# A change to a kernel

A Trainium2 kernel in raw Bass. Each change is traced through the code before it is run; then its result is given, and at the end why.

## The inputs

The reference program's inputs, by name, type and shape:

~~~text
L0_attn_x: float32 [4, 512, 128]
L0_attn_Wq: float32 [128, 1024]
L0_attn_Wk: float32 [128, 1024]
L0_attn_Wv: float32 [128, 1024]
L0_attn_Wo: float32 [1024, 128]
L0_attn_bo: float32 [128]
L0_ffn_gate_w: float32 [128, 8]
L0_ffn_gate_b: float32 [8]
L0_ffn_W1: float32 [8, 128, 512]
L0_ffn_b1: float32 [8, 512]
L0_ffn_W2: float32 [8, 512, 128]
L0_ffn_b2: float32 [8, 128]
L0_c: float32 [4, 128]
L0_wmod: float32 [128, 768]
L1_attn_Wq: float32 [128, 128]
L1_attn_bq: float32 [128]
L1_attn_Wkd: float32 [128, 64]
L1_attn_bkd: float32 [64]
L1_attn_Wku: float32 [32, 256]
L1_attn_bku: float32 [256]
L1_attn_Wo: float32 [128, 128]
L1_attn_bo: float32 [128]
L1_ffn_gate_w: float32 [8, 128]
L1_ffn_w1: float32 [8, 448, 128]
L1_ffn_w2: float32 [8, 128, 448]
L1_ffn_w3: float32 [8, 448, 128]
L1_c: float32 [4, 128]
L1_wmod: float32 [128, 768]
L2_attn_norm_w: float32 [128]
L2_attn_W_in: float32 [128, 192]
L2_attn_b_in: float32 [192]
L2_attn_W_x: float32 [64, 64]
L2_attn_b_x: float32 [64]
L2_attn_W_dt: float32 [64, 64]
L2_attn_b_dt: float32 [64]
L2_attn_W_out: float32 [64, 128]
L2_attn_b_out: float32 [128]
L2_ffn_gate_w: float32 [15, 128]
L2_ffn_fc1_w: float32 [15, 256, 128]
L2_ffn_fc1_b: float32 [15, 256]
L2_ffn_geglu_mult: float32 [15, 128]
L2_ffn_fc2_w: float32 [15, 128, 128]
L2_ffn_fc2_b: float32 [15, 128]
L2_ffn_s_fc1_w: float32 [512, 128]
L2_ffn_s_fc1_b: float32 [512]
L2_ffn_s_geglu_mult: float32 [256]
L2_ffn_s_fc2_w: float32 [128, 256]
L2_ffn_s_fc2_b: float32 [128]
L2_c: float32 [4, 128]
L2_wmod: float32 [128, 768]
L3_attn_Wq: float32 [128, 1024]
L3_attn_Wk: float32 [128, 1024]
L3_attn_Wv: float32 [128, 1024]
L3_attn_Wo: float32 [1024, 128]
L3_attn_bo: float32 [128]
L3_ffn_rms_w: float32 [128]
L3_ffn_gate_w: float32 [64, 128]
L3_ffn_w13: float32 [64, 128, 128]
L3_ffn_w2: float32 [64, 64, 128]
L3_ffn_sw_gate: float32 [128, 64]
L3_ffn_sw_up: float32 [128, 64]
L3_ffn_sw_down: float32 [64, 128]
L3_c: float32 [4, 128]
L3_wmod: float32 [128, 768]
~~~

## The kernel

This version passes the check below. Parts that the changes do not touch are left out, as marked.

~~~python
from contextlib import ExitStack, contextmanager
import concourse.bass as bass
from concourse import mybir
import numpy as np
ALU = mybir.AluOpType
ACT = mybir.ActivationFunctionType
F32 = mybir.dt.float32
F32R = mybir.dt.float32r
BF16 = mybir.dt.bfloat16
I32 = mybir.dt.int32
U32 = mybir.dt.uint32
AX_X = mybir.AxisListType.X
P = 128
B = 4
S = 512
Q = S // P
NT = B * Q
T = B * S
# ... lines 19 to 23 left out
PV_COLS = 96
NEG = -1.0e30
class Signal:
    def __init__(self, sem):
        self.sem = sem
        self.base = 0
    def __call__(self, n):
        return self.sem, self.base + n
# ... lines 32 to 36 left out
def signal(core, name):
    if name not in core.signals:
        core.signals[name] = Signal(core.ctx.enter_context(core.nc.semaphore(name)))
    return core.signals[name]
def stage_ends(core, **totals):
    for name, total in totals.items():
        core.signals[name].base += total
# ... lines 44 to 47 left out
def setup(core, x, ct, wmod):
    nc = core.nc
    sb = lambda name, shape, dt=F32: core.ctx.enter_context(nc.sbuf_tensor(name, shape, dt))
    core.x = sb("x_tok", [P, NT, P])
    core.h = sb("h_feat", [P, T])
# ... lines 53 to 58 stand in the diff
    core.scale = sb("scale", [P, LAYERS, 2, B])
    core.gate = sb("gate", [P, LAYERS, 2, B, P])
    core.g_rows = nc.dram_tensor("g_rows", [17, T], F32).ap()
    core.zeros = sb("zeros", [P, 1024])
    core.slots_in = nc.dram_tensor("slots_in", [L3_SLOTS, P], F32).ap()
# ... lines 64 to 70 stand in the diff
    with ExitStack() as ctx:
        tmp = lambda name, shape, dt=F32: ctx.enter_context(nc.sbuf_tensor(name, shape, dt))
        w_sb = tmp("wmod_sb", [P, LAYERS, 6, P])
# ... lines 74 to 80 left out
        with nc.Block() as block:
            @block.sync
            def _(sp):
# ... lines 84 to 90 stand in the diff
                                 core.zeros[:]).then_inc(zeroed.sem, 16)
                sp.wait_ge(*x_loaded(16))
            @block.gpsimd
            def _(pool):
                pool.memset(core.zeros[:], 0.0).then_inc(consts.sem, 1)
                for m in (core.ident, core.ident_bf, core.mask):
# ... lines 97 to 103 stand in the diff
                pool.affine_select(out=core.mask[:], in_=core.mask[:], compare_op=ALU.is_ge, fill=NEG, base=0,
                                   pattern=[[-1, P]], channel_multiplier=1).then_inc(consts.sem, 1)
            @block.scalar
            def _(act):
                act.wait_ge(*loaded(32))
                act.activation(sc[:], c_sb[:], ACT.Silu).then_inc(silu_c.sem, 1)
                for n, (l, k) in enumerate(rows):
                    if n % 2:
                        act.wait_ge(*gate_psum(n + 1))
                        act.copy(core.gate[:, l, k], gate_ps[:, n % 4]).then_inc(by_act.sem, 1)
            @block.tensor
            def _(pe):
                pe.wait_ge(*silu_c(1))
                pe.wait_ge(*loaded(32))
                for j, part in enumerate((2, 5, 0, 1, 3, 4)):
# ... lines 119 to 123 left out
                pe.wait_ge(*consts(CONSTS))
                for n, (l, k) in enumerate(rows):
                    if n >= 4:
                        pe.wait_ge(*(by_act if n % 2 else by_dve)((n - 4) // 2 + 1))
                    for b in range(B):
                        mm = pe.matmul(gate_ps[:, n % 4, b, :], gate_f[:, k, l, b:b + 1].broadcast_to([P, P]),
                                       core.ident[:], start=True, stop=True)
                    mm.then_inc(gate_psum.sem, 1)
            @block.vector
            def _(dve):
# ... lines 134 to 144 left out
                for half in range(2):
                    dve.tensor_copy(core.shift[:, :, half, :], mod_ps[:, 2 + 2 * half]).then_inc(mod_free.sem, 1)
                    dve.tensor_scalar(core.scale[:, :, half, :], mod_ps[:, 3 + 2 * half], 1.0, None,
                                      ALU.add).then_inc(mod_free.sem, 1)
                for n, (l, k) in enumerate(rows):
# ... lines 150 to 152 left out
    stage_ends(core, loaded=32, x_loaded=16, consts=CONSTS, silu_c=1, mod_psum=1, mod_free=4, gate_step=4, gate_psum=2 * LAYERS,
               gate_by_act=LAYERS, gate_by_dve=LAYERS)
def layer_norm(core, layer, half):
    nc = core.nc
    stats, aggr, var, std, rstd, shift, xn_dve, xn_act, tr, done = (signal(core, n) for n in (
        "ln_stats", "ln_aggr", "ln_var", "ln_std", "ln_rstd", "ln_shift", "ln_normed_dve", "ln_normed_act",
        "ln_transposed", "ln_h"))
    with ExitStack() as ctx:
        tmp = lambda name, shape, dt=F32: ctx.enter_context(nc.sbuf_tensor(f"{name}_{layer}{half}", shape, dt))
# ... lines 162 to 168 left out
        ps = ctx.enter_context(nc.psum_tensor(f"ln_ps_{layer}{half}", [P, 2, S], F32))
        tiles = lambda b: range(Q * b, Q * b + Q)
        all_tiles = lambda b: slice(Q * b, Q * b + Q)
        by_dve, by_act = lambda b: tiles(b)[:Q // 2], lambda b: tiles(b)[Q // 2:]
        with nc.Block() as block:
            @block.vector
            def _(dve):
                def statistics(b):
                    for t in tiles(b):
                        last = dve.bn_stats(st[:, t, :], core.x[:, t, :])
                    last.then_inc(stats.sem, 1)
                def variance(b):
                    dve.wait_ge(*stats(b + 1))
                    for t in tiles(b):
# ... lines 183 to 206 left out
            def _(act):
# ... lines 208 to 216 left out
                def modulate(b):
                    act.wait_ge(*tr(b + 1))
                    act.activation(core.h[:, b * S:(b + 1) * S], ps[:, b % 2, :], ACT.Identity,
                                   bias=core.shift[:, layer, half, b:b + 1],
                                   scale=core.scale[:, layer, half, b:b + 1]).then_inc(done.sem, 1)
# ... lines 222 to 230 left out
            def _(pe):
                for b in range(B):
# ... lines 233 to 236 left out
                    for q in range(Q):
                        mm = pe.transpose(ps[:, b % 2, q * P:(q + 1) * P], xm[:, Q * b + q, :], core.ident[:])
                    mm.then_inc(tr.sem, 1)
    stage_ends(core, ln_stats=B, ln_aggr=B, ln_var=B, ln_std=B, ln_rstd=B, ln_shift=B, ln_normed_dve=B,
               ln_normed_act=B, ln_transposed=B, ln_h=B)
def v_width(dv):
    return HEADS * (dv + 1) + PV_COLS - (dv + 1)
def values(core, name, source, w, bias, width):
    nc = core.nc
    loaded, vps, va, vd, v_ones = (signal(core, n) for n in ("loaded", "v_psum", "v_by_act", "v_by_dve", "v_ones"))
    w_cleared = signal(core, "w_cleared")
# ... lines 248 to 253 left out
    with ExitStack() as ctx:
# ... lines 255 to 257 left out
        heads = cols // dv
        head_columns = lambda tiles, h, n: v[:, tiles, h * (dv + 1):(h + n) * (dv + 1)]\
            .rearrange("p t (h e) -> p t h e", e=dv + 1)
        def out_of(t, c):
            return head_columns(slice(t, t + per), c * heads, heads)[:, :, :, 0:dv]
        with nc.Block() as block:
            @block.gpsimd
            def _(pool):
                if bias is not None:
                    pool.memset(w_sb[:], 0.0).then_inc(w_cleared.sem, 1)
                pool.memset(head_columns(slice(0, NT), 0, HEADS)[:, :, :, dv], 1.0).then_inc(v_ones.sem, 1)
# ... lines 269 to 277 left out
            def _(pe):
                pe.wait_ge(*loaded(16 if bias is None else 32))
                for n, (t, c) in enumerate(jobs):
# ... lines 281 to 288 left out
            def _(act):
                for n, (t, c) in enumerate(jobs):
# ... lines 291 to 295 left out
            def _(dve):
                for n, (t, c) in enumerate(jobs):
# ... lines 298 to 301 left out
    stage_ends(core, loaded=16 if bias is None else 32, v_psum=len(jobs), v_by_act=len(jobs) // 2,
             v_by_dve=len(jobs) // 2, v_ones=2,
             w_cleared=0 if bias is None else 1)
def values_by_parts(core, name, w, width):
    nc = core.nc
    loaded, vps, va, vd, v_ones, w_high, w_split, h_high, h_split = (signal(core, n) for n in (
# ... lines 308 to 310 left out
    with ExitStack() as ctx:
        tmp = lambda n, dt=F32: ctx.enter_context(nc.sbuf_tensor(f"{n}_{name}", [P, width], dt))
        w_sb, w_hi, w_lo = tmp("wv"), tmp("wv_high", F32R), tmp("wv_low", F32R)
        ps = ctx.enter_context(nc.psum_tensor(f"v_ps_{name}", [P, 4, C], F32))
        heads = C // dv
        head_columns = lambda t, h, n: v[:, t, h * (dv + 1):(h + n) * (dv + 1)]\
            .rearrange("p (h e) -> p h e", e=dv + 1)
        out_of = lambda t, c: head_columns(t, c * heads, heads)[:, :, 0:dv]
        bank = lambda n: ps[:, n % 4, :].rearrange("p (h c) -> p h c", c=dv)
        columns = lambda c: slice(c * C, (c + 1) * C)
        tokens = lambda b: slice(b * S, (b + 1) * S)
        with nc.Block() as block:
# ... lines 323 to 331 left out
            def _(pe):
                for n, (t, c) in enumerate(jobs):
# ... lines 334 to 339 left out
                    at = slice(t * P, (t + 1) * P)
# ... lines 341 to 343 left out
            def _(act):
                def high(b):
                    act.copy(core.h_hi[:, tokens(b)], core.h[:, tokens(b)]).then_inc(h_high.sem, 1)
                high(0)
                act.wait_ge(*loaded(16))
                for c in range(width // C):
                    act.copy(w_hi[:, columns(c)], w_sb[:, columns(c)]).then_inc(w_high.sem, 1)
                for n, (t, c) in enumerate(jobs):
# ... lines 352 to 357 left out
            def _(dve):
# ... lines 359 to 367 left out
                for n, (t, c) in enumerate(jobs):
# ... lines 369 to 373 left out
    stage_ends(core, loaded=16, v_psum=len(jobs), v_by_act=len(jobs) // 2, v_by_dve=len(jobs) // 2, v_ones=2,
               w1_high=width // C, w1_split=width // C, h_high=B, h_split=B)
def attention(core, layer, groups, dv, causal, k_source, wq, wk, wo, bo, q_bias=None, k_bias=None, minus=None,
              q_scale=1.0, k_scale=1.0):
    nc = core.nc
    hpg = HEADS // groups
    Q_STEP = 4
    hv = hpg * dv
    split8 = minus is not None
    KK = wk.shape[1]
    NG = B * groups
    (loaded, out_scaled, x_biased, q_full, k_full, q_plain, k_plain, q_high, k_high, q_made, k_made, s_full,
     neg_max, diag_made, probs_full, probs, o_full, sums_inverse, ctx_ready, ctx_t_full, ctx_turned, y_full, x_added,
     q_cleared) = (signal(core, n) for n in (
         "loaded", "out_scaled", "x_biased", "q_full", "k_full", "q_plain", "k_plain", "q_high", "k_high", "q_made",
         "k_made", "s_full", "neg_max", "diag_made", "probs_full", "probs", "o_full", "sums_inverse", "ctx_ready",
         "ctx_t_full", "ctx_turned", "y_full", "x_added", "q_cleared"))
# ... lines 391 to 397 stand in the diff
        tmp = lambda name, shape, dt=F32: ctx.enter_context(nc.sbuf_tensor(f"{name}_{layer}", shape, dt))
        psum = lambda name, shape: ctx.enter_context(nc.psum_tensor(f"{name}_{layer}", shape, F32))
        wq_s = tmp("wq_slot", [P, 2, P])
        wk_s = tmp("wk_slot", [P, 2, P])
        if not split8:
            w_hi, w_lo = tmp("w_high", [P, 2, 2, P], F32R), tmp("w_low", [P, 2, 2, P], F32R)
        if split8:
# ... lines 405 to 410 left out
        bo_sb = tmp("bo_sb", [P, P])
        bog = tmp("bo_gated", [P, B, P])
# ... lines 413 to 422 stand in the diff
        ctx_t = tmp("ctx_t", [P, S])
        s_ps = psum("s_ps", [P, 2, S])
        p_ps = psum("p_ps", [P, 2, S])
        o_ps = psum("o_ps", [P, 2, Q, P])
        turn_ps = psum("turn_ps", [P, S])
# ... lines 428 to 430 left out
        tile_of = lambda i: Q - 1 - i if split8 else i
        keys = lambda i: (i + 1) * P if causal else S
# ... lines 433 to 438 stand in the diff
            def _(sp):
                sp.dma_start(wo_sb[:], wo.rearrange("g f n -> f g n")).then_inc(loaded.sem, 16)
                sp.dma_start(bo_sb[:], bo.broadcast_to([P, P])).then_inc(loaded.sem, 16)
                if split8:
# ... lines 443 to 448 left out
                if KK < P:
                    sp.wait_ge(*rows_cleared(1))
                load(0, 0)
                load(1, 1)
                with sp.Fori(1, NG // 2) as i:
                    for s in range(2):
                        sp.wait_ge(*(k_full if split8 else w_split)(2 * (i - 1) + s + 1))
                        load(2 * i + s, s)
            @block.gpsimd
            def _(pool):
                def split(g, s):
# ... lines 460 to 462 left out
                    for m, w in enumerate((wq_s, wk_s)):
# ... lines 464 to 466 left out
                    for m, w in enumerate((wq_s, wk_s)):
                        last = pool.tensor_tensor(w_lo[:, s, m, :], w[:, s, :], w_hi[:, s, m, :].bitcast(F32),
                                                  ALU.subtract)
                    last.then_inc(w_split.sem, 1)
# ... lines 471 to 476 stand in the diff
                if hv < P:
                    pool.memset(ctx_t[:], 0.0).then_inc(rows_cleared.sem, 1)
                    pool.memset(wog[:], 0.0).then_inc(rows_cleared.sem, 1)
                    pool.wait_ge(*rows_cleared(clears))
                pool.wait_ge(*loaded(loads))
                for b in range(B):
                    pool.tensor_tensor(wog[0:hv, b], wo_sb[:],
                                       core.gate[0:hv, layer, 0, b, :].unsqueeze(1).broadcast_to([hv, groups, P]),
# ... lines 485 to 489 left out
                for b in range(B):
                    xb = core.x[:, Q * b:Q * b + Q, :]
                    pool.tensor_tensor(xb, xb, bog[:, b, :].unsqueeze(1).broadcast_to([P, Q, P]), ALU.add)\
                        .then_inc(x_biased.sem, 1)
                if causal or not split8:
                    def select(g, h, i):
                        n = (g * hpg + h) * Q + i
                        pool.wait_ge(*probs(n + 1))
                        own = pt[:, h % 2, i, i * P:(i + 1) * P]
                        pool.tensor_tensor(tick[:, h * Q + i:h * Q + i + 1], core.zeros[:, 0:1], core.zeros[:, 0:1], ALU.add)
                        pool.affine_select(out=own, in_=own, compare_op=ALU.is_ge, fill=0.0, base=0, pattern=[[1, P]],
                                           channel_multiplier=-1).then_inc(masked.sem, 1)
                    def window(g, s, last=False):
                        if not split8 and not last:
                            split(g + 2, s)
                        if causal:
# ... lines 506 to 508 left out
                    with pool.Fori(0, NG // 2 - 1) as i:
                        window(2 * i, 0)
                        window(2 * i + 1, 1)
                    window(NG - 2, 0, last=True)
                    window(NG - 1, 1, last=True)
            @block.tensor
            def _(pe):
                def project(out, m, w, source, g, s):
                    tokens = bass.ds(batch(g) * S, S)
                    if split8:
# ... lines 519 to 521 left out
                def project_q(g, s, turned):
                    pe.wait_ge(*(wslot[s](32 * (g // 2) + 32) if split8 else w_split(g + 1)))
                    if turned is not None:
                        pe.wait_ge(*turned)
                    project(turn_ps[:], 0, wq_s, core.h, g, s).then_inc(q_full.sem, 1)
# ... lines 527 to 530 left out
                def scores(g, s, h, i):
                    n = (g * hpg + h) * Q + i
                    if i == 0:
                        pe.wait_ge(*q_made(g * hpg + h + 1))
                        pe.wait_ge(*(k_made(g + 1) if split8 else k_high(g * hpg + h + 1)))
                    if not (among_first(g, h, 1) and i < 2):
                        pe.wait_ge(*neg_max(n - 1))
                    q = tile_of(i)
                    mm = pe.matmul(s_ps[:, i % 2, 0:keys(q)], q_st[:, s, h, q * P:(q + 1) * P],
                                   k_a[:, s, h % k_heads, 0:keys(q)], start=True, stop=True)
                    if causal:
# ... lines 542 to 544 left out
                def scores_t(g, s, h, i):
                    j = g * hpg + h
                    if not (among_first(g, h, 1) and i < 2):
                        pe.wait_ge(*probs(j * Q + i - 1))
# ... lines 549 to 563 stand in the diff
                    if i == 0 and not among_first(g, h, 2):
                        pe.wait_ge(*ctx_ready(j - 1))
                    last = i if causal else Q - 1
                    for c in range(last + 1):
                        mm = pe.matmul(o_ps[:, h % 2, i, 0:PV_COLS], pt[:, h % 2, c, i * P:(i + 1) * P],
                                       core.v[:, batch(g) * Q + c,
                                              bass.ds((in_batch(g) * hpg + h) * (dv + 1), PV_COLS)],
                                       start=c == 0, stop=c == last)
                    if i == Q - 1:
                        mm.then_inc(o_full.sem, 1)
                def turn_ctx(g, s, left):
                    pe.wait_ge(*left)
                    pe.wait_ge(*ctx_ready((g + 1) * hpg))
                    for q in range(Q):
                        mm = pe.transpose(turn_ps[0:hv, q * P:(q + 1) * P],
                                          ctx_sb[:, s, q].rearrange("p h e -> p (h e)"), core.ident[:])
                    mm.then_inc(ctx_t_full.sem, 1)
                def project_out(g, left):
                    pe.wait_ge(*left)
                    pe.wait_ge(*ctx_turned(g + 1))
                    for q in range(Q):
                        mm = pe.matmul(add_ps[:, q * P:(q + 1) * P], ctx_t[:, q * P:(q + 1) * P],
                                       wog[:, batch(g), in_batch(g), :], start=True, stop=True)
                    mm.then_inc(y_full.sem, 1)
                def window(g, s, turned, added, first=False, out=True):
# ... lines 589 to 607 stand in the diff
                                project_k(g + 1, 1 - s, added)
                project_q(0, 0, None)
                project_k(0, 0, None)
                window(0, 0, q_made(hpg), k_made(k_heads), first=True, out=False)
                window(1, 1, q_made(2 * hpg), k_made(2 * k_heads), out=False)
                pe.wait_ge(*out_scaled(2 * B))
                with pe.Fori(1, NG // 2 - 1) as i:
                    for s in range(2):
                        g = 2 * i + s
# ... lines 617 to 622 stand in the diff
                turn_ctx(NG - 2, 0, ctx_turned(NG - 2))
                for i in range(Q):
                    times_v(NG - 1, hpg - 1, i)
                project_out(NG - 2, x_added(NG - 2))
                turn_ctx(NG - 1, 1, ctx_turned(NG - 1))
                project_out(NG - 1, x_added(NG - 1))
            @block.scalar
            def _(act):
                def high_of_q(g, s, h):
                    if h == 0:
                        act.wait_ge(*q_full(g + 1))
                    if split8 and h == 0:
                        act.activation(q_f[:], turn_ps[:], ACT.Identity, scale=q_scale,
                                       bias=qb_s[:, bass.ds(in_batch(g), 1)]).then_inc(q_plain.sem, 1)
# ... lines 637 to 642 stand in the diff
                        act.wait_ge(*k_full(g + 1))
                    if split8 and h == 0:
                        act.activation(k_f[:], add_ps[:], ACT.Identity, scale=k_scale,
                                       bias=kb_s[:, bass.ds(in_batch(g), 1)]).then_inc(k_plain.sem, 1)
                        act.wait_ge(*k_plain(g + 1))
                        act.copy(k_h[:], k_f[:]).then_inc(k_high.sem, 1)
                    elif not split8:
# ... lines 650 to 658 stand in the diff
                    act.activation(pt[:, h % 2, i, seen_by(i)], p_ps[:, i % 2, seen_by(i)], ACT.Exp)\
                        .then_inc(probs.sem, 1)
                def copy_ctx(g):
                    act.wait_ge(*ctx_t_full(g + 1))
                    act.copy(ctx_t[0:hv, :], turn_ps[0:hv, :]).then_inc(ctx_turned.sem, 1)
                def window(g, s, first=False, out=True, last=False):
# ... lines 665 to 672 stand in the diff
                                exps(g, h - 1, i)
                            elif not first:
                                exps(g - 1, hpg - 1, i)
                            if step - Q_STEP in (1, 2) and not last:
                                high_of_q(g + 1, 1 - s, step - Q_STEP - 1)
                            if step - Q_STEP in (2, 3) and not last:
# ... lines 679 to 692 stand in the diff
                    window(2 * i, 0)
                    window(2 * i + 1, 1)
                window(NG - 2, 0)
                window(NG - 1, 1, last=True)
                for i in range(Q):
                    exps(NG - 1, hpg - 1, i)
                copy_ctx(NG - 2)
                copy_ctx(NG - 1)
            @block.vector
            def _(dve):
                def low_of_q(g, s, h):
                    if split8:
                        dve.wait_ge(*q_high(g + 1))
                        r = slice(h * 32, h * 32 + 32)
                        dve.scalar_tensor_tensor(q_st[r, s, h, :], q_h[r, :].bitcast(F32), minus_s[r, 0:1], q_f[r, :],
                                                 ALU.mult, ALU.add).then_inc(q_made.sem, 1)
                    else:
                        dve.wait_ge(*q_high(g * hpg + h + 1))
                        dve.scalar_tensor_tensor(q_st[other(h), s, h, :], turn_ps[half(h), :], q_scale,
                                                 q_st[half(h), s, h, :].bitcast(F32), ALU.mult, ALU.subtract)\
                           .then_inc(q_made.sem, 1)
                def lows_of_k(g, s, h):
                    if split8:
                        dve.wait_ge(*k_high(g + 1))
                        dve.scalar_tensor_tensor(k_a[:, s, 0, :], k_h[:].bitcast(F32), minus_s[:, 1:2], k_f[:],
                                                 ALU.mult, ALU.add).then_inc(k_made.sem, 1)
                    else:
# ... lines 720 to 735 stand in the diff
                    dve.reciprocal(inv[:, h % 2, :], o_ps[:, h % 2, :, dv]).then_inc(sums_inverse.sem, 1)
                    dve.wait_ge(*sums_inverse(j + 1))
                    dve.tensor_tensor(ctx_sb[:, s, :, h, :], o_ps[:, h % 2, :, 0:dv],
                                      inv[:, h % 2, :].unsqueeze(2).broadcast_to([P, Q, dv]), ALU.mult)\
# ... lines 740 to 743 left out
                    dve.tensor_tensor(xb, xb, add_ps[:].rearrange("p (q d) -> p q d", q=Q), ALU.add)\
                       .then_inc(x_added.sem, 1)
# ... lines 746 to 751 stand in the diff
                                back = (hpg - 1 - (h - 3)) // hpg
                                if not among_first(g, h, 3):
# ... lines 754 to 758 left out
                            if split8 and step == Q_STEP + 4 and not last:
                                lows_of_k(g + 1, 1 - s, 0)
                            if not split8 and step in (0, 1) and not among_first(g, 0, 1):
# ... lines 762 to 766 left out
                for h in range(k_heads):
# ... lines 768 to 771 left out
                with dve.Fori(1, NG // 2 - 1) as i:
                    window(2 * i, 0)
# ... lines 774 to 779 stand in the diff
                add_to_x(NG - 1)
    heads = NG * hpg
# ... lines 782 to 790 stand in the diff
    K = 3 if kind == "renormed" else 2
    loaded, full, step, to_exp, exped, iotas = (signal(core, n) for n in
                                                ("loaded", "logits_full", "dve_step", "to_exp", "exped", "iotas"))
    g_cleared = signal(core, "g_cleared")
    counts = {}
    with ExitStack() as ctx:
        tmp = lambda name, shape, dt=F32: ctx.enter_context(nc.sbuf_tensor(f"{name}_r{layer}", shape, dt))
# ... lines 798 to 813 left out
        over_e = lambda a: a.unsqueeze(2).broadcast_to([P, NT, E])
        val = lambda k: top[:, :, k]
        with nc.Block() as block:
            @block.sync
            def _(sp):
# ... lines 819 to 821 left out
                if gate_b is not None:
                    sp.dma_start(gb[:], gate_b.broadcast_to([P, E])).then_inc(loaded.sem, 16)
            @block.gpsimd
            def _(pool):
                pool.iota(iota_i[:], pattern=[[1, E]], base=0, channel_multiplier=0).then_inc(iotas.sem, 1)
# ... lines 827 to 842 left out
            def _(dve):
# ... lines 844 to 857 left out
                if gate_b is not None:
                    dve.wait_ge(*loaded(32))
                    link(dve.tensor_tensor(lg[:], ps[:], gb[:].unsqueeze(1).broadcast_to([P, NT, E]), ALU.add))
# ... lines 861 to 869 left out
                for k in range(K):
                    last = dve.tensor_tensor(hot[:, k], iota[:].unsqueeze(1).broadcast_to([P, NT, E]),
# ... lines 872 to 879 left out
                elif kind == "jitter":
# ... lines 881 to 928 left out
    stage_ends(core, loaded=16 if gate_b is None else 32, logits_full=1, dve_step=counts["step"], to_exp=counts["exps"],
             exped=counts["exps"], g_cleared=2 if chosen is None else 0, iotas=2 if kind == "renormed" else 1)
class ExpertWeights:
    def __init__(self, core, ctx, layer, w1, w2, mult=None):
        tmp = lambda name, shape, dt=F32: ctx.enter_context(core.nc.sbuf_tensor(f"{name}_e{layer}", shape, dt))
        self.w1, self.w2, self.mult, self.zeros = w1, w2, mult, core.zeros
# ... lines 935 to 940 left out
        self.slot = [signal(core, "weights_slot0"), signal(core, "weights_slot1")]
        self.loads = 2 + (mult is not None)
        (self.w1_high, self.w1_split, self.w2_scaled, self.w2_high, self.w2_split) = (
            signal(core, n) for n in ("w1_high", "w1_split", "w2_scaled", "w2_high", "w2_split"))
# ... lines 945 to 955 left out
    def split_w2(self, pool, e, s):
        if self.mult is not None:
            pool.tensor_tensor(self.w2_m[:, s, :], self.w2_s[:, s, :],
                               self.mu_s[:, s, :].broadcast_to([self.FR, self.w2_m.shape[2]]), ALU.mult)\
# ... lines 960 to 962 left out
def gate_rows(core, layer, E, b2):
    nc = core.nc
    loaded, turned, g_copied, g_stored = (signal(core, n) for n in ("loaded", "g_turned", "g_copied", "g_stored"))
    with ExitStack() as ctx:
        t_ps = ctx.enter_context(nc.psum_tensor(f"g_t_ps_{layer}", [P, B, S], F32))
        with nc.Block() as block:
# ... lines 969 to 984 left out
            def _(act):
                for b in range(B):
                    act.wait_ge(*turned(b + 1))
                    act.copy(core.g_t[0:E, b * S:(b + 1) * S], t_ps[0:E, b, :]).then_inc(g_copied.sem, 1)
    stage_ends(core, loaded=0 if b2 is None else 16, g_turned=B, g_copied=B, g_stored=16)
def experts(core, layer, E, FR, FB, func, weights, b1=None, biased=True):
# ... lines 991 to 1005 left out
    with ExitStack() as ctx:
        tmp = lambda name, shape, dt=F32: ctx.enter_context(nc.sbuf_tensor(f"{name}_e{layer}", shape, dt))
# ... lines 1008 to 1028 left out
        with nc.Block() as block:
            @block.sync
            def _(sp):
# ... lines 1032 to 1035 left out
                def load_token_weights(e, s, k):
                    if old(e, 2):
                        sp.wait_ge(*weighed((e - 2) * U + (k + 1) * U // 2))
                    half = slice(k * T // 2, (k + 1) * T // 2)
# ... lines 1040 to 1118 left out
            def _(act):
                ahead = 2 if glu else 1
                def high(n, u):
# ... lines 1122 to 1124 left out
                    act.copy(a_hi[:, u % 4, :], a_f[:, u % 4, :]).then_inc(a_high.sem, 1)
# ... lines 1126 to 1142 left out
                for b in range(B):
                    act.copy(h_hi[:, b * S:(b + 1) * S], core.h[:, b * S:(b + 1) * S]).then_inc(h_high.sem, 1)
                run(act, window)
                for b in range(B):
                    act.wait_ge(*down_done(E * U - U + (b + 1) * FB))
                    act.copy(y_sb[:, b, :], y_ps[:, b, :]).then_inc(y_copied.sem, 1)
# ... lines 1149 to 1211 left out
    stage_ends(core, h_high=B, h_split=B, up_full=units, activated=units, product_made=units if glu else 0,
               weighed=units, a_high=units, a_made=units, down_done=units, w1_high=E, w1_split=E,
               w2_scaled=E if weights.mult is not None else 0, w2_high=E, w2_split=E, y_copied=B, y_turned=B, dve_step=B,
               weights_slot0=16 * loads * ((E + 1) // 2), weights_slot1=16 * loads * (E // 2),
               biases_slot0=16 * ((E + 1) // 2) if b1 is not None else 0,
               biases_slot1=16 * (E // 2) if b1 is not None else 0,
# ... lines 1218 to 1258 left out
    stage_ends(core, loaded=32, lat_psum=B, lat_gelu=B, lat_made=B, lat_rest_set=2)
def rms_norm(core, name, layer, half, eps, w, out_tok, out_feat):
    nc = core.nc
    names = ("loaded", "squared", "sq_summed", "rms_step", "rms_root", "h_turned", "h_scaled", "n_turned", "n_made")
    (loaded, squared, summed, step, root, h_turned, h_scaled, n_turned, n_made) = (signal(core, n) for n in names)
    with ExitStack() as ctx:
        tmp = lambda nm, shape, dt=F32: ctx.enter_context(nc.sbuf_tensor(f"{nm}_{name}", shape, dt))
# ... lines 1266 to 1274 left out
        with nc.Block() as block:
# ... lines 1276 to 1316 left out
            def _(dve):
# ... lines 1318 to 1322 left out
                for b in range(B):
                    dve.wait_ge(*h_turned(b + 1))
                    h3 = h_ps[:, b % 2, :].rearrange("p (q d) -> p q d", q=Q)
                    dve.tensor_tensor(hg[:, b % 2], h3, core.gate[:, layer, half, b, :].unsqueeze(1)
                                      .broadcast_to([P, Q, P]), ALU.mult).then_inc(step.sem, 1)
# ... lines 1328 to 1333 left out
    stage_ends(core, loaded=16, squared=B, sq_summed=1, rms_step=2 + B, rms_root=1, h_turned=B, h_scaled=B, n_turned=B,
             n_made=B)
def gated_scan(core, layer, xn, w_in, b_uz, b_g, w_x, w_dt, b_xdt, w_out, b_out):
# ... lines 1337 to 1340 left out
    (loaded, p_full, uz_made, sg_made, ud_full, ut_made, dt_made, step, y_made, out_full, out_added, cleared) = (
        signal(core, n) for n in names)
    with ExitStack() as ctx:
        tmp = lambda nm, shape, dt=F32: ctx.enter_context(nc.sbuf_tensor(f"gs_{nm}", shape, dt))
# ... lines 1345 to 1354 left out
        o_ps = ctx.enter_context(nc.psum_tensor("gs_o", [P, 2, S], F32))
# ... lines 1356 to 1435 left out
    stage_ends(core, loaded=128, gs_cleared=4, p_full=B, uz_made=B, sg_made=B, ud_full=B, ut_made=B, dt_made=B, scan_step=3 * B,
             y_made=B, out_full=B, out_added=B)
def dispatch(core, hot, ws, idx_f, slot, tokens):
    nc = core.nc
    step, tri_set, m_set, r_set, pos_full, slot_set, scattered = (signal(core, n) for n in (
        "dve_step", "tri_set", "m_set", "r_set", "pos_full", "slot_set", "scattered"))
# ... lines 1442 to 1444 left out
    with ExitStack() as ctx:
        tmp = lambda name, shape, dt=F32: ctx.enter_context(nc.sbuf_tensor(f"d_{name}", shape, dt))
# ... lines 1447 to 1449 left out
        before = tmp("before", [P, NT, E], BF16)
# ... lines 1451 to 1455 left out
        with nc.Block() as block:
            @block.gpsimd
            def _(pool):
                pool.memset(ones[:], 1.0).then_inc(tri_set.sem, 1)
                pool.wait_ge(*tri_set(1))
                pool.affine_select(out=tri[:], in_=ones[:], compare_op=ALU.is_gt, fill=0.0, base=0, pattern=[[1, P]],
                                   channel_multiplier=-1).then_inc(tri_set.sem, 1)
# ... lines 1463 to 1509 left out
    stage_ends(core, dve_step=counts["step"], tri_set=2, m_set=1, r_set=NT, pos_full=1, slot_set=1, scattered=32 * NT,
             slots_zeroed=16 * ZERO_FILLS)
# ... lines 1512 to 1527 left out
        tmp = lambda name, shape, dt=F32: ctx.enter_context(nc.sbuf_tensor(f"se_{name}", shape, dt))
# ... lines 1529 to 1643 left out
    stage_ends(core, loaded=16, hh_cleared=1, y_cleared=1, xb_turned=NW, xt_made=NW, gu_full=NW, silu_made=NW, hh_made=NW, yb_full=NW, yb_copied=NW,
             ring_slot0=12 * NW, ring_slot1=12 * NW, ring_slot2=12 * NW, ring_slot3=12 * NW,
             stored_even=8 * NW, stored_odd=8 * NW)
def combine(core, xn, ws, slot, y, w_gate, w_up, w_down):
# ... lines 1648 to 1650 left out
    (loaded, gu_full, silu_made, hh_made, shared_full, step) = (signal(core, n) for n in names)
    gathered = [signal(core, f"gathered{b}") for b in range(B)]
    with ExitStack() as ctx:
        tmp = lambda name, shape, dt=F32: ctx.enter_context(nc.sbuf_tensor(f"cm_{name}", shape, dt))
# ... lines 1655 to 1659 left out
        sh = ctx.enter_context(nc.psum_tensor("cm_sh", [P, B, S], F32))
        with nc.Block() as block:
# ... lines 1662 to 1697 left out
            def _(dve):
# ... lines 1699 to 1705 left out
                for b in range(B):
                    dve.wait_ge(*shared_full(b + 1))
                    dve.wait_ge(*gathered[b](16 * 2 * Q))
                    for k in range(2):
                        for q in range(Q):
                            t = b * Q + q
                            base = sh[:, b, q * P:(q + 1) * P] if k == 0 else acc[:, t, :]
# ... lines 1713 to 1723 left out
    stage_ends(core, loaded=48, gu_full=B, silu_made=B, hh_made=B, shared_full=B, mix_step=3 * B,
             **{f"gathered{b}": 32 * Q for b in range(B)})
# ... lines 1726 to 1795 left out
    both = np.stack([w.reshape(e, blocks, f // blocks, k) for w in (first, second)], 2)
# ... lines 1797 to 1805 left out
def moe_tensors(core, layer, E, w1, w2, mult=None):
    nc = core.nc
    with nc.sbuf_tensor(f"g{layer}", [P, E, NT], F32) as core.g, \
         nc.sbuf_tensor(f"g_t{layer}", [P, T], F32) as core.g_t, \
         nc.sbuf_tensor(f"b2_{layer}", [P, P], F32) as core.b2, \
         ExitStack() as ctx:
        yield ExpertWeights(core, ctx, layer, w1, w2, mult)
def build(nc, d, out, stages=None):
    on = lambda s: stages is None or s in stages
    with ExitStack() as ctx:
        core = Core(nc, ctx)
        setup(core, d["x"], d["ct"], d["wmod"])
        if on("a0"):
            layer_norm(core, 0, 0)
            with nc.sbuf_tensor("v0", [P, NT, v_width(64)], F32) as core.v, \
                 nc.sbuf_tensor("h_high0", [P, T], F32R) as core.h_hi, \
                 nc.sbuf_tensor("h_low0", [P, T], F32R) as core.h_lo:
                values_by_parts(core, "l0", d["l0_wv"], HEADS * 64)
                attention(core, 0, 8, 64, False, core.h, d["l0_wq"], d["l0_wk"], d["l0_wo"], d["l0_bo"],
                          q_scale=64 ** -0.5)
# ... lines 1826 to 1831 left out
        if on("a1"):
            layer_norm(core, 1, 0)
            with nc.sbuf_tensor("v1", [P, NT, v_width(8)], F32) as core.v, nc.sbuf_tensor("lat", [P, T], F32) as lat:
# ... lines 1835 to 1844 left out
        if on("a2"):
            layer_norm(core, 2, 0)
            with nc.sbuf_tensor("xn2", [P, T], F32) as xn, nc.sbuf_tensor("xnt2", [P, NT, P], F32) as xn_tok:
# ... lines 1848 to 1856 left out
        if on("a3"):
            layer_norm(core, 3, 0)
            with nc.sbuf_tensor("v3", [P, NT, v_width(64)], F32) as core.v, \
                 nc.sbuf_tensor("h_high3", [P, T], F32R) as core.h_hi, \
                 nc.sbuf_tensor("h_low3", [P, T], F32R) as core.h_lo:
                values_by_parts(core, "l3", d["l3_wv"], HEADS * 64)
                attention(core, 3, 8, 64, True, core.h, d["l3_wq"], d["l3_wk"], d["l3_wo"], d["l3_bo"],
                          q_scale=64 ** -0.5)
        if on("f3"):
            layer_norm(core, 3, 1)
            with ExitStack() as half:
                sb = lambda name, shape, dt=F32: half.enter_context(nc.sbuf_tensor(name, shape, dt))
# ... lines 1869 to 1898 left out
~~~

## The check

Each version is built for the chip and then run in the instruction-level simulator with its race detector on. The run must end, and the outputs must be finite and agree with the reference within bounds. A version can fail by a data race, a semaphore race, a deadlock, NaN or inf, wrong values, a read of memory that it has not written, or a refusal by the build. The simulator fills memory that was never written with NaN and refuses most reads of bytes that still belong to an earlier tile.

## Change 1, to the kernel above

~~~diff
--- before.py
+++ after.py
@@ -53,6 +53,7 @@
     core.ident = sb("ident", [P, P])
     core.ident_bf = sb("ident_bf", [P, P], BF16)
     core.mask = sb("causal_mask", [P, P], BF16)
+    core.own_tile = sb("own_tile", [P, S])
     core.ones = sb("ones", [P, P])
     core.ones_r = sb("ones_r", [P, P], F32R)
     core.shift = sb("shift", [P, LAYERS, 2, B])
@@ -64,7 +65,7 @@
     core.slots_out = nc.dram_tensor("slots_out", [L3_SLOTS, P], F32).ap()
     zeroed = signal(core, "slots_zeroed")
     x_loaded = signal(core, "x_loaded")
-    CONSTS = 9
+    CONSTS = 11
     (loaded, consts, silu_c, mod_psum, mod_free, gate_step, gate_psum, by_act, by_dve) = (signal(core, n) for n in (
         "loaded", "consts", "silu_c", "mod_psum", "mod_free", "gate_step", "gate_psum", "gate_by_act", "gate_by_dve"))
     rows = [(l, k) for l in range(LAYERS) for k in range(2)]
@@ -84,7 +85,7 @@
                 sp.dma_start(c_sb[:], ct).then_inc(loaded.sem, 16)
                 sp.dma_start(w_sb[:], wmod).then_inc(loaded.sem, 16)
                 sp.dma_start(core.x[:], x.rearrange("b (q p) d -> p (b q) d", p=P)).then_inc(x_loaded.sem, 16)
-                sp.wait_ge(*consts(6))
+                sp.wait_ge(*consts(7))
                 for k in range(ZERO_FILLS):
                     part = L3_SLOTS // ZERO_FILLS
                     sp.dma_start(core.slots_in[k * part:(k + 1) * part, :].rearrange("(p r) d -> p (r d)", p=P),
@@ -97,7 +98,10 @@
                     pool.memset(m[:], 0.0).then_inc(consts.sem, 1)
                 for m in (core.ones[:], core.ones_r[:].bitcast(F32)):
                     pool.memset(m, 1.0).then_inc(consts.sem, 1)
-                pool.wait_ge(*consts(6))
+                pool.memset(core.own_tile[:], 0.0).then_inc(consts.sem, 1)
+                pool.wait_ge(*consts(7))
+                pool.affine_select(out=core.own_tile[:], in_=core.own_tile[:], compare_op=ALU.not_equal, fill=1.0,
+                                   base=0, pattern=[[-1, Q], [0, P]], channel_multiplier=1).then_inc(consts.sem, 1)
                 for m in (core.ident, core.ident_bf):
                     pool.affine_select(out=m[:], in_=m[:], compare_op=ALU.not_equal, fill=1.0, base=0,
                                        pattern=[[-1, P]], channel_multiplier=1).then_inc(consts.sem, 1)
@@ -391,7 +395,8 @@
     wslot = [signal(core, "weights_slot0"), signal(core, "weights_slot1")]
     loads = 16 * (5 if split8 else 2)
     rows_cleared = signal(core, "rows_cleared")
-    masked, k_low = signal(core, "masked"), signal(core, "k_low")
+    masked, b_cleared, max_turned, max_placed = (signal(core, n) for n in (
+        "masked", "b_cleared", "max_turned", "max_placed"))
     w_high, w_split = signal(core, "w_high"), signal(core, "w_split")
     clears = (KK < P) + 2 * (hv < P)
     with ExitStack() as ctx:
@@ -413,10 +418,13 @@
         q_st = tmp("q_parts", [P, 2, hpg, S], F32R)
         k_heads = 1 if split8 else hpg
         k_a = tmp("k_parts_a", [P, 2, k_heads, S], F32R)
-        k_b = None if split8 else tmp("k_parts_b", [P, 2, k_heads, S], F32R)
+        if split8:
+            diag = tmp("max_diag", [P, 2, Q, P], F32R)
+        else:
+            k_b = tmp("k_parts_b", [P, 2, hpg, S], F32R)
+            q_b = tmp("q_parts_b", [P, 2, hpg, S], F32R)
         pt = tmp("probs_t", [P, 2, Q, S])
         nm = tmp("neg_max", [P, 2, Q])
-        diag = tmp("max_diag", [P, 2, Q, P], F32R)
         inv = tmp("inv_sums", [P, 2, Q])
         tick = tmp("tick", [P, hpg * Q])
         ctx_sb = tmp("ctx_sb", [P, 2, Q, hpg, dv])
@@ -433,6 +441,8 @@
         seen_by = lambda i: slice(i * P if causal else 0, S)
         half = lambda h: slice(h % 2 * 64, h % 2 * 64 + 64)
         other = lambda h: half(h + 1)
+        max_rows = lambda h: slice(other(h).start, other(h).start + Q)
+        turned_max = lambda h: o_ps[0:Q, h % 2, :, PV_COLS:]
         among_first = lambda g, h, n: isinstance(g, int) and g * hpg + h < n
         with nc.Block() as block:
             @block.sync
@@ -471,6 +481,11 @@
                 if not split8:
                     split(0, 0)
                     split(1, 1)
+                    for m in (q_b, k_b):
+                        pool.memset(m[:].bitcast(F32), 0.0).then_inc(b_cleared.sem, 1)
+                    pool.wait_ge(*b_cleared(2))
+                    for h in range(hpg):
+                        pool.memset(k_b[max_rows(h), :, h, :].bitcast(F32), 1.0).then_inc(b_cleared.sem, 1)
                 if KK < P:
                     pool.memset(wk_s[:], 0.0).then_inc(rows_cleared.sem, 1)
                 pool.memset(q_st[:].bitcast(F32), 0.0).then_inc(q_cleared.sem, 1)
@@ -549,15 +564,22 @@
                     if i == 0 and not split8:
                         pe.wait_ge(*k_made(j + 1))
                     into, seen = p_ps[:, i % 2, seen_by(i)], seen_by(i)
-                    for m, k in enumerate((k_a,) if split8 else (k_a, k_b)):
-                        pe.matmul(into, k[:, s, h % k_heads, i * P:(i + 1) * P], q_st[:, s, h, seen], start=m == 0,
-                                  stop=False)
+                    pe.matmul(into, k_a[:, s, h % k_heads, i * P:(i + 1) * P], q_st[:, s, h, seen], start=True,
+                              stop=False)
                     if i == 0:
-                        pe.wait_ge(*diag_made((j + 1) * Q))
-                    mm = pe.matmul(into, core.ones_r[:],
-                                   diag[:, h % 2, seen.start // P:Q, :].rearrange("p q k -> p (q k)"), start=False,
-                                   stop=True)
+                        pe.wait_ge(*(diag_made((j + 1) * Q) if split8 else max_placed(j + 1)))
+                    if split8:
+                        mm = pe.matmul(into, core.ones_r[:],
+                                       diag[:, h % 2, seen.start // P:Q, :].rearrange("p q k -> p (q k)"),
+                                       start=False, stop=True)
+                    else:
+                        mm = pe.matmul(into, k_b[:, s, h, i * P:(i + 1) * P], q_b[:, s, h, seen], start=False,
+                                       stop=True)
                     mm.then_inc(probs_full.sem, 1)
+                def turn_max(g, h):
+                    pe.wait_ge(*neg_max((g * hpg + h + 1) * Q))
+                    pe.matmul(turned_max(h), nm[:, h % 2, :], core.ident[:].rearrange("p (a c) -> p a c", a=Q),
+                              start=True, stop=True).then_inc(max_turned.sem, 1)
                 def times_v(g, h, i):
                     j = g * hpg + h
                     pe.wait_ge(*(masked(j * Q + i + 1) if causal else probs((j + 1) * Q)))
@@ -589,19 +611,31 @@
                     for h in range(hpg):
                         for i in range(Q):
                             scores(g, s, h, i)
-                            if h >= 1:
-                                scores_t(g, s, h - 1, i)
-                            elif not first:
-                                scores_t(g - 1, 1 - s, hpg - 1, i)
-                            if h >= 2:
-                                times_v(g, h - 2, i)
-                            elif not first:
-                                times_v(g - 1, hpg + h - 2, i)
+                            def probs_step():
+                                if h >= 1:
+                                    scores_t(g, s, h - 1, i)
+                                elif not first:
+                                    scores_t(g - 1, 1 - s, hpg - 1, i)
+                            def values_step():
+                                if h >= 2:
+                                    times_v(g, h - 2, i)
+                                elif not first:
+                                    times_v(g - 1, hpg + h - 2, i)
+                            if split8 or i:
+                                probs_step()
+                                values_step()
+                            else:
+                                if h >= 1:
+                                    turn_max(g, h - 1)
+                                elif not first:
+                                    turn_max(g - 1, hpg - 1)
+                                values_step()
+                                probs_step()
                             step = h * Q + i
                             if step == 1 and out:
                                 turn_ctx(g - 2, s, q_made((g + 1) * hpg))
                             if step == 3 and out:
-                                project_out(g - 2, k_made(g + 1) if split8 else k_low((g + 1) * hpg))
+                                project_out(g - 2, k_made((g + 1) * k_heads))
                             if step == Q_STEP and turned is not None:
                                 project_q(g + 1, 1 - s, turned)
                             if step == Q_STEP + 1 and added is not None:
@@ -617,6 +651,8 @@
                         window(g, s, ctx_turned(g - 1), x_added(g - 1))
                 window(NG - 2, 0, ctx_turned(NG - 3), x_added(NG - 3))
                 window(NG - 1, 1, None, None)
+                if not split8:
+                    turn_max(NG - 1, hpg - 1)
                 for i in range(Q):
                     scores_t(NG - 1, 1, hpg - 1, i)
                     times_v(NG - 1, hpg - 2, i)
@@ -637,6 +673,7 @@
                         act.wait_ge(*q_plain(g + 1))
                         act.copy(q_h[:], q_f[:]).then_inc(q_high.sem, 1)
                     elif not split8:
+                        act.mul(q_b[half(h), s, h, :], turn_ps[half(h), :], q_scale)
                         act.mul(q_st[half(h), s, h, :], turn_ps[half(h), :], q_scale).then_inc(q_high.sem, 1)
                 def highs_of_k(g, s, h):
                     if h == 0:
@@ -650,9 +687,6 @@
                         for rows in (half(h), other(h)):
                             last = act.mul(k_a[rows, s, h, :], add_ps[half(h), :], k_scale)
                         last.then_inc(k_high.sem, 1)
-                def repeat_low_of_k(g, s, h):
-                    act.wait_ge(*k_low(hpg * g + h + 1))
-                    act.copy(k_b[other(h), s, h, :], k_b[half(h), s, h, :].bitcast(F32)).then_inc(k_made.sem, 1)
                 def exps(g, h, i):
                     n = (g * hpg + h) * Q + i
                     act.wait_ge(*probs_full(n + 1))
@@ -665,8 +699,6 @@
                     for h in range(hpg):
                         for i in range(Q):
                             step = h * Q + i
-                            if not split8 and step in (1, 2) and not among_first(g, 0, 1):
-                                repeat_low_of_k(g, s, step - 1)
                             if step == 2 and out:
                                 copy_ctx(g - 2)
                             if h >= 1:
@@ -679,14 +711,13 @@
                                 highs_of_k(g + 1, 1 - s, step - Q_STEP - 2)
                 act.wait_ge(*loaded(loads))
                 act.wait_ge(*q_cleared(1))
+                if not split8:
+                    act.wait_ge(*b_cleared(2 + hpg))
                 if hv < P:
                     act.wait_ge(*rows_cleared(clears))
                 for h in range(2):
                     high_of_q(0, 0, h)
                     highs_of_k(0, 0, h)
-                if not split8:
-                    for h in range(hpg):
-                        repeat_low_of_k(0, 0, h)
                 window(0, 0, first=True, out=False)
                 window(1, 1, out=False)
                 with act.Fori(1, NG // 2 - 1) as i:
@@ -720,16 +751,23 @@
                         dve.wait_ge(*k_high(hpg * g + h + 1))
                         dve.scalar_tensor_tensor(k_b[half(h), s, h, :], add_ps[half(h), :], k_scale,
                                                  k_a[half(h), s, h, :].bitcast(F32), ALU.mult, ALU.subtract)\
-                           .then_inc(k_low.sem, 1)
+                           .then_inc(k_made.sem, 1)
                 def maxima(g, h, i):
                     n = (g * hpg + h) * Q + i
                     dve.wait_ge(*s_full(n + 1))
                     q = tile_of(i)
                     dve.tensor_reduce(nm[:, h % 2, q:q + 1], s_ps[:, i % 2, 0:keys(q)], AX_X, ALU.max, negate=True)\
                         .then_inc(neg_max.sem, 1)
-                    dve.wait_ge(*neg_max(n + 1))
-                    dve.tensor_scalar(diag[:, h % 2, q, :], core.ident[:], nm[:, h % 2, q:q + 1], None, ALU.mult)\
-                        .then_inc(diag_made.sem, 1)
+                    if split8:
+                        dve.wait_ge(*neg_max(n + 1))
+                        dve.tensor_scalar(diag[:, h % 2, q, :], core.ident[:], nm[:, h % 2, q:q + 1], None, ALU.mult)\
+                            .then_inc(diag_made.sem, 1)
+                def place_max(g, s, h):
+                    dve.wait_ge(*max_turned(g * hpg + h + 1))
+                    tiles = lambda a: a.rearrange("p (t a c) -> p t a c", t=Q, a=Q)
+                    dve.tensor_tensor(tiles(q_b[max_rows(h), s, h, :]),
+                                      turned_max(h).unsqueeze(1).broadcast_to([Q, Q, Q, P // Q]),
+                                      tiles(core.own_tile[0:Q, :]), ALU.mult).then_inc(max_placed.sem, 1)
                 def normalise(g, s, h):
                     j = g * hpg + h
                     dve.wait_ge(*o_full(j + 1))
@@ -746,6 +784,11 @@
                 def window(g, s, out=True, last=False):
                     for h in range(hpg):
                         for i in range(Q):
+                            if i == 0 and not split8 and not among_first(g, h, 1):
+                                if h >= 1:
+                                    place_max(g, s, h - 1)
+                                else:
+                                    place_max(g - 1, 1 - s, hpg - 1)
                             maxima(g, h, i)
                             step = h * Q + i
                             if i == 0:
@@ -774,6 +817,8 @@
                     window(2 * i + 1, 1)
                 window(NG - 2, 0)
                 window(NG - 1, 1, last=True)
+                if not split8:
+                    place_max(NG - 1, 1, hpg - 1)
                 for j in range(NG * hpg - 3, NG * hpg):
                     normalise(j // hpg, j // hpg % 2, j % hpg)
                 add_to_x(NG - 2)
@@ -782,9 +827,10 @@
     stage_ends(core, loaded=loads, weights_slot0=16 * NG, weights_slot1=16 * NG, out_scaled=2 * B, x_biased=B,
                q_full=NG, k_full=NG, q_plain=NG if split8 else 0, k_plain=NG if split8 else 0, q_high=NG if split8 else heads,
                k_high=NG if split8 else heads, q_made=heads, k_made=NG * k_heads, s_full=heads * Q, neg_max=heads * Q,
-               diag_made=heads * Q, probs_full=heads * Q, probs=heads * Q, o_full=heads, sums_inverse=heads,
+               diag_made=heads * Q if split8 else 0, probs_full=heads * Q, probs=heads * Q, o_full=heads, sums_inverse=heads,
                ctx_ready=heads, ctx_t_full=NG, ctx_turned=NG, y_full=NG, x_added=NG, q_cleared=1,
-               rows_cleared=clears, masked=heads * Q if causal else 0, k_low=0 if split8 else heads,
+               rows_cleared=clears, masked=heads * Q if causal else 0, b_cleared=0 if split8 else 2 + hpg, max_turned=0 if split8 else heads,
+               max_placed=0 if split8 else heads,
                w_high=0 if split8 else NG, w_split=0 if split8 else NG)
 def route(core, layer, E, gate_w, gate_b, kind, source=None, chosen=None, weights=None):
     nc = core.nc
~~~

### Trace

1. The hunks, in order.
- Setup: new `own_tile` [128, 512]; `CONSTS` 9 to 11; sync wait `consts(7)`; Pool gains a memset and an `affine_select`.
- Signals: `k_low` goes; `b_cleared`, `max_turned`, `max_placed` come.
- Buffers: `diag` only for split8; `q_b` [P, 2, hpg, S] F32R otherwise.
- `max_rows`, `turned_max` (`o_ps[0:4, h % 2, :, 96:128]`).
- Pool clears `q_b`, `k_b`, then sets `k_b[max_rows(h)]` to 1.
- `scores_t`: second matmul becomes `k_b` against `q_b`; new `turn_max`.
- PE window reordered at `i == 0`; `project_out` waits on `k_made`; tail `turn_max`.
- ACT: extra `mul` into `q_b`; `repeat_low_of_k` removed; `b_cleared` wait.
- DVE: `lows_of_k` increments `k_made`; new `place_max` in window and tail.
- `stage_ends` totals.

2. Constants. Pool increments: zeros 1, three memsets 4, two ones 6, `own_tile` 7, then selects for `own_tile`, `ident`, `ident_bf`, `mask` give 11. This equals `CONSTS`. `pool.wait_ge(*consts(7))` stands before the in-place select. The pattern `[[-1, Q], [0, P]]` gives p − t, so `own_tile[p, t*128:(t+1)*128]` is 1 where p = t.

3. Shapes. The printed calls pass groups 8 and dv 64; `half(h)` and `for h in range(2)` fit hpg = 2, NG = 32, 64 heads. `max_rows(0)` is 64:68 and `max_rows(1)` is 0:4. `turn_max`: stationary `nm[:, h % 2, :]` [128, 4], moving `ident` as [128, 4, 32], output [4, 4, 32] fp32 in PSUM at partition 0. `o_ps` is [P, 2, 4, 128] fp32, so each `h % 2` is one 2 KiB bank. In `place_max` one input is PSUM, one is SBUF from partition 0, so no pair of SBUF inputs starts in different quadrants. The output goes to partitions 64:68 for h = 0; the kept `low_of_q` line has the same form, PSUM `half(h)` to `q_st[other(h)]`. Whether the builder accepts the 4-dim patterns and four-partition writes is not visible in the printed lines.

4. Space. `diag` freed 2·4·128·4 = 4096 B per partition; `q_b` adds 2·2·512·4 = 8192 B; `own_tile` adds 2048 B. Net growth is 6 KiB in the unsplit layers and 2 KiB in every other stage. The total cannot be formed, as many allocations are left out.

5. Values. The first matmul gives k_hi·q_hi + k_hi·q_lo. The second gives k_lo·`q_b[half]`, plus the sum of four `max_rows` entries times 1, plus zeros. `place_max` writes `q_b[row p, t, a, c] = turned[p, a, c] * own[p, t]`, and `turned[p, a*32+c] = nm[a*32+c, p]`, so query t·128+n receives −max of tile t, token n. Only k_lo·q_lo is dropped, a second-order term. Rows outside `half` and `max_rows` stay at the memset zero, so nothing unwritten is read.

6. First writes. Are the Pool clears ordered before ACT and DVE write `q_b`, `k_b`? `b_cleared` runs 1, 2, then 3, 4; ACT has `act.wait_ge(*b_cleared(2 + hpg))`, which is 4. DVE writes `k_b[half]` after `k_high`, which ACT raises past that wait. PE reads after `k_made`. The total 2 + hpg matches `stage_ends`.

7. The new `act.mul(q_b[half(h), ...])` has no increment of its own; the next `mul` raises `q_high`. The Trainium skill, "PSUM — Partial Sum Buffer", states that the ScalarE queue is strict FIFO and that engine-attached updates fire on completion. The reader `scores_t` follows `q_made(j + 1)`, behind `q_high(j + 1)`. The rewrite for group g+1 at step 5 or 6 follows `exps(g - 1, 1, 3)`, whose `probs_full` wait covers the last PE read of that slot.

8. Deadlock test at `i == 0` for head J, with j = J − 1. PE: `scores(J, 0)`, `turn_max(j)` waits `neg_max(4J)`, `times_v(J - 2, 0)`, then `scores_t(j, 0)` waits `max_placed(J)`. DVE: `maxima(j, 3)` gives `neg_max` 4J, `place_max(j)` waits `max_turned(J)`. For J = 1: `neg_max(4)`, `max_turned(1)`, `max_placed(1)`. The tail gives 64 of each. `times_v(J - 2, 0)` waits `probs` or `masked` of head J−2 and `ctx_ready(J - 3)`, all produced earlier. `k_made(16·…)` totals NG·2 = 64, now from DVE alone. No cycle appears.

9. Waits removed with `diag`. `nm[:, j % 2]` is rewritten by `maxima(j + 2, 0)`, which waits `s_full` of a matmul issued after `turn_max(j)`; the Trainium skill, "TensorE: Matmul & The Clock Gate", states that matmuls start and end in program order. `place_max(j + 2)` on the same `q_b` slot is likewise behind `max_turned`.

10. The bank of `turn_max(j)`. It writes bank j % 2 of `o_ps`, partitions 0:4. `normalise(j - 2)` reads the same bank, all partitions: `dve.reciprocal(..., o_ps[:, h % 2, :, dv])` and `o_ps[:, h % 2, :, 0:dv]`. Is that read ordered against the new write?
- `times_v(j - 2, i)` runs in PE window j, so `o_full(j - 1)` rises after i = 3 of window j.
- DVE calls normalise at `i == 0` with `back = (hpg - 1 - (h - 3)) // hpg` and `among_first(g, h, 3)`, i.e. head J − 3 = j − 2 in window J. The call line itself is left out; the tail loop over `NG * hpg - 3` onward confirms the lag of three.
- In that trip the printed order is `place_max(j)`, `maxima(J, 0)`, then the `if i == 0` block. So `turn_max(j)` completes (`max_turned(J)`) before DVE reads head j−2.
- Columns 96:128 are disjoint from 0:65, and `start=True` clears bits, not data, per the PSUM page cited above. Head j−2's groups are finished, so its sums survive.
- For J = 3: `turn_max(2)` writes bank 0 after `times_v(0, 3)`; `place_max(2)` reads; `normalise(0)` reads afterwards.

11. The neighbours in time. After `turn_max(j)`, PE runs `times_v(J - 2, ·)` = head j−1, bank (j−1) % 2, the other bank, while `place_max(j)` reads bank j % 2. The next PE write into bank j % 2 is `times_v(j, 0)` in window j+2, behind `ctx_ready(j - 1)`, raised by `normalise(j - 2)`, which follows `place_max(j)`. At `turn_max(j)` DVE may be reading bank j % 2 only through `normalise(j - 4)` or `place_max(j - 2)`, both before `maxima(j, 3)`, whose `neg_max(4J)` the matmul waits on. Could `normalise(j - 3)` collide? It reads the other bank.

12. Open groups. `turn_max(j)` at `i == 0` falls between `times_v(j - 2, 3)` and `times_v(j, 0)`; no accumulation is open in that bank.

13. Tail. `turn_max(63)` writes bank 1 after `neg_max(256)`. DVE runs `place_max(63)`, then normalise 61, 62, 63. `times_v(62, i)` uses bank 0; `times_v(63, 0)` waits `ctx_ready(62)`, raised by `normalise(61)`.

14. `project_out(g - 2, k_made((g + 1) * 2))` frees `add_ps` after DVE's `lows_of_k`, the same increments `k_low` carried. At step 3 DVE has passed steps 0 and 1. For split8, k_heads = 1 gives `k_made(g + 1)` unchanged.

15. Weighing. No fault follows from the printed lines. The riskiest new access is `turn_max` writing into the `o_ps` bank that `normalise` reads; it is closed by `dve.wait_ge(*max_turned(g * hpg + h + 1))` standing ahead of normalise and by `neg_max((g * hpg + h + 1) * Q)`. Remaining risks, in order: a build refusal over operand forms or space, then a detector report on the uncounted `q_b` write. The forecast is a pass.

Verdict before the run: it passes the check (chance of passing: 66 in 100).

### Result

The version failed with a data race.

~~~text
RaceCondition: Serialization hazard (Pool instruction with Q7 core 0 writing SBUF partitions 64-79 then Pool instruction with Q7 core 4 writing SBUF partitions 64-79): the earlier instruction is Pool instruction #30 and engine Pool is only synchronized with Pool instructions through #29 when the current instruction issues; two Q7 cores both reading, or both writing, the same 16 SBUF partitions at the same time can corrupt data and hang the Pool engine (seen on trn2 hardware). Make the Pool engine wait for the earlier instruction's completion before it issues the current one.
Earlier instruction:
I-652 :  PL Memset wait:S[b_cleared]>=2 out=[dt.float32@k_parts_b_0_set+131072:[[2048, 4], [1024, 2], [1, 512]]] mode=Const constant=1065353216  update:S[b_cleared]++1
Current instruction:
I-654 :  PL Memset out=[dt.float32@q_parts_0_set:[[2048, 128], [1, 2048]]] mode=Const constant=0  update:S[q_cleared]++1
~~~

## Trying a fix

The message names two Pool memsets on partitions 64-79: I-652 on `k_parts_b_0`, then I-654 on `q_parts_0`. The new loop set it off: `pool.memset(k_b[max_rows(h), :, h, :].bitcast(F32), 1.0)`. `max_rows(0)` is 64:68, and offset 131072 over a row of 2048 elements gives partition 64. Q7 cores are counted from the operand's start partition, so core 0 writes there. The memset of `q_st` starts at partition 0, so core 4 writes 64-79. `pool.wait_ge(*b_cleared(2))` precedes the loop, and nothing on Pool waits for increments 3 and 4. The repair must order I-652 before any later Pool instruction from partition 0. A wait for `2 + hpg` directly after the loop also covers `wk_s`, should `KK < P` hold. The h = 1 memset starts at 0; no other printed Pool operand starts elsewhere.

~~~diff
--- before.py
+++ after.py
@@ -487,4 +487,5 @@
                     for h in range(hpg):
                         pool.memset(k_b[max_rows(h), :, h, :].bitcast(F32), 1.0).then_inc(b_cleared.sem, 1)
+                    pool.wait_ge(*b_cleared(2 + hpg))
                 if KK < P:
                     pool.memset(wk_s[:], 0.0).then_inc(rows_cleared.sem, 1)
~~~

After two clears and `hpg` sets, `b_cleared` stands at exactly `2 + hpg`, so Pool cannot start the `q_st` memset before both sets have landed. The four increments come from Pool itself and wait on nothing later, so no deadlock follows. No total and no space changes. The remaining risk is a fault hidden by this early stop: `turn_max` and `place_max` in the `o_ps` bank, or the reuse of `q_b`. The trace's orderings there hold on recount, so a pass is likelier. Chance of passing: 77 in 100.

The patched version passed the check.

The run confirms that the added wait removes the reported hazard and that no second fault shows in the simulator; the patched version was not run on a chip. This cures the fault: Pool holds the 128-partition memset until both narrow ones have completed. It gives up only the Pool overlap at that point and keeps every part of the change. The try's "any later Pool instruction from partition 0" is too wide: the h = 1 memset starts at partition 0 too, but it writes only partitions 0:4, so it need not wait for I-652, and the patch does not make it wait. What must wait is a later Pool instruction in which another core writes partitions 64-79.

## Why change 1 failed

The tensors share no bytes; the rule that decides is the message's own, that two Q7 cores must not write the same 16 partitions at once. The Trainium skill, "GPSIMD Engine Reference", states that consecutive Pool instructions are no barrier between cores. Before the change, the printed Pool operands ahead of the `q_st` memset all started at partition 0, so each core kept its own partitions. Whether the two cores meet on a chip depends on timing.

The trace in hindsight. Step 6 asked too little. It asked "Are the Pool clears ordered before ACT and DVE write `q_b`, `k_b`?" and counted `b_cleared` 1 to 4 correctly, but only for other engines. No step looked at the Pool neighbours of the new `k_b` memsets. Step 3 had already found "`max_rows(0)` is 64:68", and the same hunk prints the `q_st` memset with no wait above `b_cleared(2)`, so the pair was visible before the run.

Step 15's "No fault follows from the printed lines" is false, and its ranking missed this access. Step 8's "`k_made(16·…)`" is garbled; the total 64 holds. Its "64 of each" holds for `max_turned` and `max_placed`; `neg_max` totals 256, as step 13 has it.

Step 9's "`place_max(j + 2)` on the same `q_b` slot" is false: `q_b` is indexed by `s` and `h`, so with hpg = 2 head j + 2 uses the other `s`, and the slot comes back at head j + 4. The ordering still holds, since `scores_t` of head j is issued before `turn_max(j + 4)`, whose `max_turned` count `place_max(j + 4)` awaits. The patched version passed with these lines untouched.

To carry over. When a change adds a Pool instruction, count the Q7 cores from each operand's start partition. Where a different core in an earlier or later Pool instruction also writes the same 16 partitions, or both cores read them, even in another tensor, check that Pool waits for the earlier instruction's completion before it issues the later one.
